# A change to a kernel

A Trainium2 kernel in raw Bass. Each change is traced through the code before it is run; then its result is given, and at the end why.

## The inputs

From the reference program:

~~~python
kernel_name = 'mk_adaln_d1_jaxref_r8_68e664'
_drawn_inputs = setup_inputs
def setup_inputs(seed: int=0):
    np.random.seed(seed)
    _w = jnp.asarray
    def _L0_attn_setup():
        import jax, jax.numpy as jnp
        import numpy as np
        N_HEADS = 16
        HIDDEN = 128
        HEAD_DIM = 64
        BSZ = 4
        SEQ = 128
        SCALE = HEAD_DIM ** (-0.5)
        key = jax.random.key(seed)
        k_x, k_q, k_k, k_v, k_o = jax.random.split(key, 5)
        s = HIDDEN ** (-0.5)
        return {'x': jax.random.normal(k_x, (BSZ, SEQ, HIDDEN), dtype=jnp.float32), 'wq': jax.random.normal(k_q, (N_HEADS * HEAD_DIM, HIDDEN), dtype=jnp.float32) * s, 'wk': jax.random.normal(k_k, (N_HEADS * HEAD_DIM, HIDDEN), dtype=jnp.float32) * s, 'wv': jax.random.normal(k_v, (N_HEADS * HEAD_DIM, HIDDEN), dtype=jnp.float32) * s, 'wo': jax.random.normal(k_o, (HIDDEN, N_HEADS * HEAD_DIM), dtype=jnp.float32) * s}
    _L0_attn_in = _L0_attn_setup()
    def _L0_ffn_setup():
        import jax, jax.numpy as jnp
        import numpy as np
        NUM_EXPERTS = 8
        TOP_K = 2
        ROUTE_SCALE = 1.0
        DIM = 128
        HID = 128
        B, S = (2, 512)
        key = jax.random.key(seed)
        ks = jax.random.split(key, 9)
        sc = 0.05
        return {'x': jax.random.normal(ks[0], (B, S, DIM), dtype=jnp.float32), 'gate_w': jax.random.normal(ks[1], (NUM_EXPERTS, DIM), dtype=jnp.float32) * sc, 'w1': jax.random.normal(ks[2], (NUM_EXPERTS, HID, DIM), dtype=jnp.float32) * sc, 'w2': jax.random.normal(ks[3], (NUM_EXPERTS, DIM, HID), dtype=jnp.float32) * sc, 'w3': jax.random.normal(ks[4], (NUM_EXPERTS, HID, DIM), dtype=jnp.float32) * sc, 'sw1': jax.random.normal(ks[5], (HID, DIM), dtype=jnp.float32) * sc, 'sw2': jax.random.normal(ks[6], (DIM, HID), dtype=jnp.float32) * sc, 'sw3': jax.random.normal(ks[7], (HID, DIM), dtype=jnp.float32) * sc, 'expert_bias': jnp.zeros((NUM_EXPERTS,), dtype=jnp.float32)}
    _L0_ffn_in = _L0_ffn_setup()
    _L0_c = _w((lambda *s: np.random.randn(*s).astype(np.float32) * 0.05)(1, 128))
    _L0_wmod = _w((lambda *s: np.random.randn(*s).astype(np.float32) * 0.05)(128, 6 * 128) * 128 ** (-0.5))
    _d = {'L0_attn_x': _L0_attn_in['x'], 'L0_attn_wq': _L0_attn_in['wq'], 'L0_attn_wk': _L0_attn_in['wk'], 'L0_attn_wv': _L0_attn_in['wv'], 'L0_attn_wo': _L0_attn_in['wo'], 'L0_ffn_gate_w': _L0_ffn_in['gate_w'], 'L0_ffn_w1': _L0_ffn_in['w1'], 'L0_ffn_w2': _L0_ffn_in['w2'], 'L0_ffn_w3': _L0_ffn_in['w3'], 'L0_ffn_sw1': _L0_ffn_in['sw1'], 'L0_ffn_sw2': _L0_ffn_in['sw2'], 'L0_ffn_sw3': _L0_ffn_in['sw3'], 'L0_ffn_expert_bias': _L0_ffn_in['expert_bias'], 'L0_c': _L0_c, 'L0_wmod': _L0_wmod}
    _x0 = _d['L0_attn_x']
    _d['L0_attn_x'] = jax.random.normal(jax.random.fold_in(jax.random.key(seed), 1), (1, 2048, 128), dtype=_x0.dtype)
    del _x0
    return _d
def setup_inputs(seed=0):
    import zlib
    import numpy as np
    out = dict(_drawn_inputs(seed))
    spreads = {'L0_ffn_expert_bias': (0.0, 0.8)}
    factors = {'L0_ffn_gate_w': 6.704,
     'L0_ffn_w1': 5.904,
     'L0_ffn_w2': 5.826,
     'L0_ffn_w3': 5.79,
     'L0_ffn_sw1': 8.0,
     'L0_ffn_sw2': 8.0,
     'L0_ffn_sw3': 8.0}
    for name, (base, spread) in spreads.items():
        noise = np.random.default_rng([zlib.crc32(name.encode()), seed]).standard_normal(out[name].shape)
        drawn = base * np.exp(spread * noise) if base else spread * noise
        out[name] = jnp.asarray(drawn.astype(out[name].dtype))
    for name, factor in factors.items():
        out[name] = (out[name] * factor).astype(out[name].dtype)
    return out
~~~

## The kernel

This version passes the check below. Parts that the changes do not touch are left out, as marked.

~~~python
from contextlib import ExitStack
import concourse.bass as bass
from concourse import mybir
F32 = mybir.dt.float32
F32R = mybir.dt.float32r
ALU = mybir.AluOpType
ACT = mybir.ActivationFunctionType
AX = mybir.AxisListType
P = 128
TOKENS, DIM = 2048, 128
HEADS, HEAD_DIM = 16, 64
BLOCKS = TOKENS // P
CHUNKS = HEADS
POSITIONS = P * CHUNKS
HALF = POSITIONS // 2
BANK = 512
TILES = CHUNKS
PAIRS = TILES // 2
UNITS = 2 * HEADS
EXPERTS, HID = 8, 128
SCALE = HEAD_DIM ** -0.5
EPS = 1e-5
PROBS = 8
PV_BANK, JOB_BANK, PEAK_BANK = 4, 5, 6
# ... lines 25 to 37 stand in the diff
READY_BLOCKS = 12
PROJECTIONS = [("q", 0), ("k", 0), ("k", 1), ("q", 1), ("v", 0), ("v", 1)]
def key_tile(kt):
    return kt // 8, kt % 8 // 2, kt % 2
def chunk_of(kt):
    half, pair, odd = key_tile(kt)
    return half * 8 + pair * 2 + odd
def side_jobs(half, sums=True, project=True, pairs=True, early=True, last_unit=False):
    places = [[] for _ in range(4 * PAIRS)]
    for place, (kind, i) in LONG_JOBS[half].items():
        if sums if kind in ("sum", "out") else pairs if kind == "shift" else project:
            places[place].append((kind, i))
    if pairs:
        for i in range(EARLY_PAIRS, PEAK_PAIRS):
            places[2 * (i - EARLY_PAIRS) + 1].append(("pair", i))
    if early:
        for i in range(EARLY_PAIRS):
            places[2 * (PEAK_PAIRS - EARLY_PAIRS + i) + 1].append(("pair", i))
    if project:
# ... lines 57 to 63 stand in the diff
            places[place].append(job)
    return [places[4 * step:4 * step + 4] for step in range(PAIRS)]
def build(nc, x, wq, wk, wv, wo, gate_w, w1, w2, w3, sw1, sw2, sw3, expert_bias, cond, wmod, out):
    with ExitStack() as ctx:
        def sb(name, shape, dt=F32):
            return ctx.enter_context(nc.sbuf_tensor(name, shape, dt))
        def sem(name):
            return ctx.enter_context(nc.semaphore(name))
# ... lines 72 to 82 left out
        k_hi = sb("k_hi", [P, 2, HALF], F32R)
        k_swap_hi = sb("k_swap_hi", [P, 2, HALF], F32R)
        d_hi = sb("d_hi", [P, 2, HALF], F32R)
# ... lines 86 to 92 stand in the diff
        minus_col = sb("minus_col", [P, 1])
        v_sb = sb("v_sb", [P, 2, CHUNKS * HEAD_DIM])
        probs = sb("probs", [P, PROBS, HALF])
# ... lines 96 to 102 stand in the diff
        ident = sb("ident", [P, P])
        ones = sb("ones", [P, P])
        eps = sb("eps", [P, 1])
# ... lines 106 to 120 left out
        earlier = sb("earlier", [P, EXPERTS, EXPERTS])
        ps = ctx.enter_context(nc.psum_tensor("ps", [P, 8, BANK], F32))
# ... lines 123 to 127 left out
        first_loaded = sem("first_loaded")
        x_loaded, cond_loaded, wmod_loaded = sem("x_loaded"), sem("cond_loaded"), sem("wmod_loaded")
        w_loaded = {n: sem(n + "_loaded") for n in ("wq", "wk", "wv", "wo", "ffn", "small")}
        consts, minus_ready, shifts_zero = sem("consts"), sem("minus_ready"), sem("shifts_zero")
        cond_exp, mod_ready, mod_psum = sem("cond_exp"), sem("mod_ready"), sem("mod_psum")
        ln_step, std_ready = sem("ln_step"), sem("std_ready")
        normed, normed_pool = sem("normed"), sem("normed_pool")
        folded = sem("folded")
        first_turned = sem("first_turned")
        turned = sem("turned")
        kept = sem("kept")
        warm, shift_ln_ready = sem("warm"), sem("shift_ln_ready")
        dve_chain = sem("dve_chain")
        head_copied = sem("head_copied")
        job_full, job_free = sem("job_full"), sem("job_free")
# ... lines 143 to 155 stand in the diff
        PROLOGUE_JOBS = len(PROJECTIONS) + 1
        def jobs_at(t):
            return PROLOGUE_JOBS if isinstance(t, int) and t == 0 else t * (2 * JOBS_PER_HEAD) + (PROLOGUE_JOBS - 1)
        class Job:
            def __init__(self, earlier, bank=JOB_BANK):
                self.earlier, self.full = earlier, earlier + 1
                self.ps = ps[:, bank, :]
        class Tail:
            def __init__(self, n):
                self.n, self.full = n, n + 1
                self.bank = PEAK_BANK + n % 2 if n < TAIL_PAIRED else PEAK_BANK + 1
                self.earlier = n - 1 if n < TAIL_PAIRED else n
# ... lines 168 to 178 stand in the diff
                for half in (0, 1):
                    final_head = last and p == 1
                    plan = side_jobs(half, sums=not (first and p == 0 and half == 0), project=not final_head,
# ... lines 182 to 192 stand in the diff
                                         for s in plan for pl in s for kind, _ in pl)
        LAST_SUM = Job(LAST_JOBS, PEAK_BANK + 1)
        TAIL = [("turn", 0), ("turn", 1), ("turn", 2), ("logits", 0), ("weights", 0), ("weights", 1), ("weights", 2),
# ... lines 196 to 237 left out
        def layernorm_apply(eng, src, dst, blocks):
            for b in blocks:
                eng.tensor_scalar(dst[:, b, :], src[:, b, :], mean_var[:, b, 0:1], rstd[:, b:b + 1],
                                  ALU.subtract, ALU.mult).then_inc(normed, 1)
# ... lines 242 to 264 left out
        weights_ready = sem("weights_ready")
        select_ready = sem("select_ready")
        bcast, bcast_kept = sem("bcast"), sem("bcast_kept")
        weighted_ready = sem("weighted_ready")
        ups, silued, inner_ready, inner_w_ready = sem("ups"), sem("silued"), sem("inner_ready"), sem("inner_w_ready")
        downs, out_ready = sem("downs"), sem("out_ready")
# ... lines 271 to 277 left out
        def spread(pe, m):
# ... lines 279 to 281 left out
            if e == 0:
                pe.wait_ge(tail_free, tail("weights", g).full)
# ... lines 284 to 290 left out
        def keep_spread(act, m):
# ... lines 292 to 298 left out
            act.copy(token_weight[n % 4], ps[:, n % 2, :]).then_inc(bcast_kept, 1)
        def weigh_tokens(pool, m):
# ... lines 301 to 307 left out
            pool.tensor_tensor(weighted[m % 2], hT[:, g * BANK:(g + 1) * BANK], token_weight[n % 4],
                               ALU.mult).then_inc(weighted_ready, 1)
        def ffn_pe(pe, tail_job, project):
# ... lines 311 to 322 left out
            for m in range(ITEMS):
# ... lines 324 to 330 left out
                if m == 0:
                    pe.wait_ge(o_copied, UNITS)
                if m == 1:
                    pe.wait_ge(job_free, LAST_JOBS)
                    pe.wait_ge(mid_ready, HEADS - 1)
# ... lines 336 to 342 stand in the diff
                    tail_job(*LATE_AFTER[m])
            down(ITEMS - 1)
        def gating_act(act, kind, i):
            job = tail(kind, i)
            act.wait_ge(tail_full, job.full)
            cols = slice(i * BANK, (i + 1) * BANK)
# ... lines 349 to 351 left out
            if kind == "logits":
                blocks = gating_blocks(i)
                act.activation(gate_exp[:, blocks[0]:blocks[-1] + 1, :],
                               job.ps[:, 0:len(blocks) * EXPERTS].rearrange("p (b e) -> p b e", e=EXPERTS), ACT.Exp,
                               scale=-1.0).then_inc(tail_free, 1)
            if kind == "weights":
                act.copy(weightT[:, cols], job.ps[0:LOW_ROW + EXPERTS, :]).then_inc(tail_free, 1)
# ... lines 359 to 374 left out
        def gate(dve, link, i):
            dve.wait_ge(tail_free, tail("logits", i).full)
# ... lines 377 to 394 left out
            dve.tensor_tensor(weight_nat[:, at, LOW_ROW:LOW_ROW + EXPERTS], gate_den[:, at], weight_hi[:, at, :],
                              ALU.subtract).then_inc(weights_ready, 1)
        def ffn_dve(dve, link):
# ... lines 398 to 404 left out
            for m in range(ITEMS):
# ... lines 406 to 409 left out
                if e == EXPERTS:
                    dve.tensor_tensor(inner_w[m % 2], silu_sb[m % 2], banks(m)[1], ALU.mult).then_inc(inner_ready, 1)
                    dve.wait_ge(inner_ready, m + 1)
                    dve.engine_nop().then_inc(inner_w_ready, 1)
                else:
                    dve.tensor_tensor(inner[m % 2], silu_sb[m % 2], banks(m)[1], ALU.mult).then_inc(inner_ready, 1)
                    dve.wait_ge(inner_ready, m + 1)
                    dve.tensor_tensor(inner_w[m % 2], inner[m % 2], token_weight[routed(m) % 4],
                                      ALU.mult).then_inc(inner_w_ready, 1)
                if m == LATE_STATS:
                    dve.wait_ge(mid_ready, HEADS)
# ... lines 421 to 429 left out
        def ffn_store(sp):
            for g in range(GROUPS):
                sp.wait_ge(out_ready, g + 1)
                sp.dma_start(out[0, g * BANK:(g + 1) * BANK, :].rearrange("(b p) d -> p b d", p=P),
                             x_out[g % 2].rearrange("p (b d) -> p b d", d=DIM)).then_inc(stored[g % 2], 16)
            for n in (0, 1):
                sp.wait_ge(stored[n], 16 * (GROUPS // 2))
        @block.sync
        def _(sp):
            sp.dma_start(x_in[:, 0, :], x[0, 0:P, :]).then_inc(first_loaded, 16)
            sp.dma_start(wmod_nat[:, 0:768], wmod).then_inc(wmod_loaded, 16)
# ... lines 441 to 444 left out
            sp.dma_start(x_in[:, 1:16, :], x[0, P:2048, :].rearrange("(b p) d -> p b d", p=P)).then_inc(x_loaded, 16)
            sp.dma_start(wv_nat.rearrange("p (b d) -> p b d", d=DIM),
                         wv.rearrange("(b p) d -> p b d", p=P)).then_inc(w_loaded["wv"], 16)
            sp.dma_start(wo_nat, wo.rearrange("h (c d) -> h c d", d=P)).then_inc(w_loaded["wo"], 16)
            sp.dma_start(gate_nat[:, :], gate_w).then_inc(w_loaded["small"], 16)
            sp.dma_start(bias_row[:, :], expert_bias.rearrange("(a e) -> a e", a=1)).then_inc(w_loaded["small"], 16)
            def send_shift(job, target_half):
                sp.wait_ge(job_free, job.full)
# ... lines 453 to 457 left out
            def swap(parity, i, src, dst, signal):
                cols = slice(i * BANK, (i + 1) * BANK)
                for at, to in ((HEAD_DIM, 0), (0, HEAD_DIM)):
                    sp.dma_start(dst[to:to + HEAD_DIM, parity, cols].bitcast(F32),
                                 src[at:at + HEAD_DIM, parity, cols].bitcast(F32)).then_inc(signal, 16)
# ... lines 463 to 471 stand in the diff
            sp.dma_start(w3_nat, w3.rearrange("e f d -> f e d")).then_inc(w_loaded["ffn"], 16)
            sp.dma_start(w2_nat, w2.rearrange("e d f -> d e f")).then_inc(w_loaded["ffn"], 16)
            sp.dma_start(sw1_nat, sw1).then_inc(w_loaded["ffn"], 16)
# ... lines 475 to 482 stand in the diff
                local = 0
                for p, half, head, unit, plan in units(t):
                    for places in plan:
                        for jobs in places:
                            for kind, i in jobs:
# ... lines 488 to 499 stand in the diff
            act.dma_start(cond_c[:, 0:1], cond.rearrange("a d -> d a")).then_inc(cond_loaded, 16)
            act.wait_ge(consts, 4)
# ... lines 502 to 504 left out
            act.activation(cond_c[:, 1:2], cond_c[:, 0:1], ACT.Exp, scale=-1.0).then_inc(cond_exp, 1)
# ... lines 506 to 521 left out
            def side(job, kind, i, parity):
                cols = slice(i * BANK, (i + 1) * BANK)
                if kind in ("q", "k"):
                    act.wait_ge(job_full, job.full)
                    act.copy((q_hi if kind == "q" else k_hi)[:, parity, cols], job.ps).then_inc(hi_ready, 1)
                    if kind == "k":
                        act.copy(k_raw[:, P + i * BANK:P + (i + 1) * BANK], job.ps).then_inc(raw_ready, 1)
# ... lines 529 to 546 stand in the diff
                if (kind, i) == ("pair", 0):
                    for n in range(len(FIRST_SETUP), len(FIRST_SETUP + SECOND_SETUP)):
                        keep_setup(n)
                    layernorm_root(act, range(1, BLOCKS), 2)
                    act.wait_ge(shift_ln_ready, 1)
                    for b in range(1, POOL_FROM):
                        act.activation(x_mid[:, b, :], x_in[:, b, :], ACT.Identity, scale=rstd[:, b:b + 1],
# ... lines 554 to 556 left out
                    act.activation(wo_nat, wo_nat, ACT.Copy, scale=mod[:, 2:3]).then_inc(folded, 1)
                    act.wait_ge(w_loaded["ffn"], 96)
                    act.activation(w2_nat, w2_nat, ACT.Copy, scale=mod[:, 5:6]).then_inc(folded, 1)
                    act.activation(sw2_nat, sw2_nat, ACT.Copy, scale=mod[:, 5:6]).then_inc(folded, 1)
                    act.activation(std[:, 0:1], eps[:, :], ACT.Exp)
                if kind == "pair":
                    for n in setup_after.get(i, []):
                        keep_setup(n)
                if kind == "v" and i == 0:
                    act.wait_ge(kept, len(SETUP))
# ... lines 567 to 576 stand in the diff
                    if half == 0 and not last_head:
                        copy_head(head + 1)
                    for step, places in enumerate(plan):
                        for place, jobs in enumerate(places):
                            if place < 2:
                                kt = 2 * step + place
                                act.wait_ge(scored, unit * TILES + (kt + 1))
                                if not (first and kt < PROBS):
                                    old = kt - PROBS
                                    if kt % 2 == 0:
                                        act.wait_ge(pv_done, unit * PAIRS + (old // 2 + 1))
                                    act.wait_ge(added, unit * (TILES - 1) + (adds(old % TILES)
                                                - (TILES - 1 if old < 0 else 0)))
                                act.activation(probs[:, kt % PROBS, :],
                                               ps[:, 2 * place:2 * place + 2, :].rearrange("p a b -> p (a b)"),
                                               ACT.Exp, scale=SCALE).then_inc(exped, 1)
# ... lines 593 to 611 stand in the diff
            keep_spread(act, 1)
            ffn_act(act)
        @block.gpsimd
        def _(pool):
            pool.memset(ident[:, :], 0.0).then_inc(consts, 1)
            pool.memset(ones[:, :], 1.0).then_inc(consts, 1)
# ... lines 618 to 622 left out
            pool.memset(earlier[:, :, :], 0.0).then_inc(consts, 1)
            pool.wait_ge(consts, 5)
            for e in range(1, EXPERTS):
                pool.memset(earlier[:, e, 0:e], 1.0).then_inc(consts, 1)
            pool.wait_ge(shift_ln_ready, 1)
            for b in range(POOL_FROM, BLOCKS):
                pool.tensor_scalar(x_mid[:, b, :], x_in[:, b, :], mean_var[:, b, 0:1], rstd[:, b:b + 1],
                                   ALU.subtract, ALU.mult).then_inc(normed_pool, 1)
            def add_tile(unit, half, kt):
                pool.wait_ge(exped, unit * TILES + (kt + 1))
                total = acc[:, half, :]
                if kt > 1:
                    pool.wait_ge(added, unit * (TILES - 1) + (kt - 1))
                pool.tensor_tensor(total, total if kt > 1 else probs[:, 0, :], probs[:, kt % PROBS, :],
                                   ALU.add).then_inc(added, 1)
            def body(t):
# ... lines 639 to 645 stand in the diff
        def _(dve):
            links = [0]
            def link(ins):
                links[0] += 1
                ins.then_inc(dve_chain, 1)
                dve.wait_ge(dve_chain, links[0])
# ... lines 652 to 654 left out
            dve.tensor_tensor(cond_c[:, 1:2], cond_c[:, 0:1], cond_c[:, 3:4], ALU.mult).then_inc(mod_psum, 1)
# ... lines 656 to 664 left out
            dve.tensor_scalar(h_head[:, :], ps[:, 4, 0:P], mod[:, 1:2], mod[:, 0:1],
                              ALU.mult, ALU.add).then_inc(head_copied, 1)
            gates = mod[:, 2:6:3]
            link(dve.tensor_scalar(mod_t[:, 0, :], gates, 0.0, None, ALU.is_ge))
            link(dve.tensor_scalar(mod_t[:, 1, :], mod_t[:, 0, :], 2.0, -1.0, ALU.mult, ALU.add))
            link(dve.tensor_tensor(mod_t[:, 2, :], mod_t[:, 1, :], gates, ALU.mult))
            link(dve.tensor_scalar(mod_t[:, 3, :], mod_t[:, 2, :], 0.25, None, ALU.max))
            dve.tensor_tensor(gates, mod_t[:, 3, :], mod_t[:, 1, :], ALU.mult).then_inc(mod_ready, 1)
            dve.wait_ge(consts, 3)
# ... lines 674 to 680 stand in the diff
                cols = slice(i * BANK, (i + 1) * BANK)
                dve.wait_ge(hi_ready, casts)
                dve.tensor_tensor(q_lo[:, parity, cols], job.ps, q_hi[:, parity, cols],
# ... lines 684 to 696 stand in the diff
                                  ALU.max).then_inc(peak_free, 1)
                if i == PEAK_PAIRS - 1:
# ... lines 699 to 701 left out
            def keep_shift(job, target_unit, target_half):
                dve.wait_ge(job_full, job.full)
                if not (isinstance(target_unit, int) and target_unit < 2):
                    dve.wait_ge(shift_ready, target_unit * 32 - 32)
                dve.tensor_copy(shift_sb[:, target_half, :], job.ps[0:8, 0:P]).then_inc(job_free, 1)
            def invert(part, job):
                n = BANK // INVERSES
# ... lines 709 to 721 stand in the diff
                dve.tensor_tensor(x_mid[:, at, :], job.ps[:, 0:DIM][:, None, :], x_in[:, at, :],
                                  ALU.add).then_inc(mid_ready, 1)
            jobs = 0
            for kind, i in PROLOGUE:
                if (kind, i) == ("pair", 0):
# ... lines 727 to 729 left out
                    link(dve.tensor_tensor(shift_ln[:, :], mean_var[:, :, 0], rstd[:, :], ALU.mult))
                    dve.tensor_scalar(shift_ln[:, :], shift_ln[:, :], -1.0, None, ALU.mult).then_inc(shift_ln_ready, 1)
                if kind == "pair":
                    pair(i % PEAK_PAIRS, i, i // PEAK_PAIRS, PEAK_BANK - i % 2 * 2)
                if kind == "q":
                    low_q(Job(jobs, PROLOGUE_BANKS[jobs]), i, 0, PROJECTIONS.index((kind, i)) + 1)
# ... lines 736 to 742 stand in the diff
            def body(t):
                local = 0
                for p, half, head, unit, plan in units(t):
                    last_unit = isinstance(t, int) and t == END_T and p == 1 and half == 1
                    if last_unit:
                        dve.wait_ge(mid_ready, READY_BLOCKS)
                        layernorm_stats(dve, link, x_mid, range(READY_BLOCKS))
                        layernorm_rstd(dve, link, range(READY_BLOCKS), 3)
                        layernorm_apply(dve, x_mid, x_in, range(READY_BLOCKS))
                        make_select(dve)
                        link(dve.memset(weight_nat, 0.0))
                    for places in plan:
                        for jobs in places:
                            for kind, i in jobs:
                                job = Job(jobs_at(t) + local)
                                if kind == "pair":
                                    target = unit + (1 if i >= EARLY_PAIRS else 2)
                                    pair(i, target * PEAK_PAIRS + i, target, PEAK_BANK)
                                if kind == "low q":
                                    low_q(Job(jobs_at(t) + (local - 1)), i, 1 - p,
                                          head * CASTS + (CASTS + PROJECTIONS.index(("q", i)) + 1))
# ... lines 764 to 770 stand in the diff
                                    scale_outputs(Job(jobs_at(t) + (local - 1)), unit, 1 - half)
                                if kind == "out":
                                    add_head(head - 1, job)
                                if kind == "shift":
                                    keep_shift(job, unit + 1, 1 - half)
                                if kind == "logits":
# ... lines 777 to 783 stand in the diff
            add_head(HEADS - 1, LAST_SUM)
            ffn_dve(dve, link)
        @block.tensor
        def _(pe):
# ... lines 788 to 832 left out
                mm = pe.matmul(ps[:, 5, i:i + 1], wmod_nat[:, i * P:(i + 1) * P], cond_c[:, 1:2], start=True, stop=True)
            mm.then_inc(mod_psum, 1)
# ... lines 835 to 841 stand in the diff
                    w = wqT if kind == "q" else wkT
                    for k in range(4):
                        at = i * BANK + k * P
# ... lines 845 to 849 left out
            def pair(i, pairs_earlier, target_head, target_parity, target_half, bank, banks_used=1):
# ... lines 851 to 859 left out
                cols = slice(stretch % 2 * BANK, (stretch % 2 + 1) * BANK)
# ... lines 861 to 865 left out
            def turn_shift(job, target_unit, head_before):
                pe.wait_ge(job_free, job.earlier)
# ... lines 868 to 871 left out
            def tail_job(kind, i):
                job = tail(kind, i)
                if job.n == 0:
                    pe.wait_ge(peak_free, UNITS * PEAK_PAIRS)
                if job.earlier > 0:
                    pe.wait_ge(tail_free, job.earlier)
# ... lines 878 to 892 left out
            def scores(p, half, head, unit, kt):
                slot = 2 * (kt % 2)
                chunks, k, odd = key_tile(kt)
                cols = slice(chunks * BANK + k * P, chunks * BANK + (k + 1) * P)
# ... lines 897 to 901 left out
                if not (first and kt < 2):
                    pe.wait_ge(exped, unit * TILES + (kt - 1))
                if kt == 0 and half == 0:
                    pe.wait_ge(swapped_d, head * D_SWAPS + D_SWAPS)
# ... lines 906 to 914 left out
                if kt < 2:
                    if kt == 0:
                        pe.wait_ge(shift_ready, unit * 32 + 32)
# ... lines 918 to 921 left out
            def weigh(p, unit, kt):
                if kt == 0 and not (isinstance(unit, int) and unit == 0):
                    pe.wait_ge(o_copied, unit)
                pe.wait_ge(exped, unit * TILES + (kt + 1))
# ... lines 926 to 932 left out
            def sum_unit(job, unit_done, half_done):
                pe.wait_ge(job_free, job.earlier)
                pe.wait_ge(added, unit_done * (TILES - 1) + (TILES - 1))
                for b in range(2):
                    at = slice(HEAD_DIM * b, HEAD_DIM * (b + 1))
                    mm = pe.matmul(job.ps[at, :], ones[:, 0:HEAD_DIM], acc[:, half_done, b * BANK:(b + 1) * BANK],
                                   start=True, stop=True, tile_position=(0, HEAD_DIM * b))
# ... lines 940 to 946 stand in the diff
                                       start=(half == 0 and k == 0), stop=(half == 1 and k == 3))
                mm.then_inc(out_full, 1)
            jobs = 0
            for kind, i in PROLOGUE:
# ... lines 951 to 961 left out
                job = Job(jobs, PROLOGUE_BANKS[jobs]) if kind in COUNTED else None
                if kind in ("q", "k", "v"):
                    side(job, kind, i, 1)
                if kind == "shift":
                    turn_shift(job, 0, None)
# ... lines 967 to 973 stand in the diff
            pe.wait_ge(job_free, PROLOGUE_JOBS)
            def body(t):
                local = 0
                for p, half, head, unit, plan in units(t):
                    first = isinstance(t, int) and t == 0 and p == 0 and half == 0
                    for step, places in enumerate(plan):
                        for place, jobs in enumerate(places):
                            if place < 2:
                                scores(p, half, head, unit, 2 * step + place)
                            elif step > 0:
                                weigh(p, unit, 2 * (step - 1) + place - 2)
                            elif not first:
                                weigh(p if half else 1 - p, unit - 1, TILES - 4 + place)
                            for kind, i in jobs:
                                job = Job(jobs_at(t) + local)
                                if kind in ("q", "k", "v"):
                                    side(job, kind, i, head + 2)
                                if kind == "pair" and i >= EARLY_PAIRS:
                                    pair(i, (unit + 1) * PEAK_PAIRS + i, head + half, p if half == 0 else 1 - p,
                                         1 - half, PEAK_BANK)
                                if kind == "pair" and i < EARLY_PAIRS:
                                    pair(i, (unit + 2) * PEAK_PAIRS + i, head + 1, 1 - p, half, PEAK_BANK)
                                if kind == "sum":
                                    sum_unit(job, unit - 1, 1 - half)
                                if kind == "out":
                                    project(head - 1, job)
                                if kind == "shift":
                                    turn_shift(job, unit + 1, head if half == 0 and not first else None)
# ... lines 1002 to 1008 stand in the diff
                tail_job(kind, i)
            spread(pe, 0)
            spread(pe, 1)
            pe.wait_ge(tail_free, TAIL_PAIRED)
            sum_unit(LAST_SUM, UNITS - 1, 1)
            ffn_pe(pe, tail_job, project)
# ... lines 1015 to 1017 left out
def kernel(**inputs):
# ... lines 1019 to 1024 left out
    for name in _INS:
        a = _np.ascontiguousarray(inputs[name])
        arrays[f"in_{name}_dram"] = a
        args.append(nc.dram_tensor(f"in_{name}_dram", a.shape, _mybir.dt.from_np(a.dtype), kind="ExternalInput").ap())
    for i, (shape, dtype) in enumerate(_OUTS):
        dt = _mybir.dt.from_np(_np.dtype(dtype))
        args.append(nc.dram_tensor(f"out_{i}_dram", shape, dt, kind="ExternalOutput").ap())
# ... lines 1032 to 1035 left out
~~~

## The check

Each version is built for the chip and then run in the instruction-level simulator with its race detector on. The run must end, and the outputs must be finite and agree with the reference within bounds. A version can fail by a data race, a semaphore race, a deadlock, NaN or inf, wrong values, a read of memory that it has not written, or a refusal by the build. The simulator fills memory that was never written with NaN and refuses most reads of bytes that still belong to an earlier tile. The race detector takes semaphore waits and drains, with what follows from them, as order. Queue order serves between TensorE's matmuls and transposes, except in the row-tile case below; on another engine it does not order a compute instruction's write after an earlier compute instruction's read, whatever the distance. It also counts as data races, when nothing orders them, two engines on one PSUM bank and 32-partition quadrant, reads included; two matmuls from different row tiles of one tiling mode into one bank and quadrant; and two Pool instructions in which different Q7 cores both read or both write the same 16 partitions, the cores being counted from each operand's start partition. A wait on an engine's compute instruction covers its earlier compute instructions. Most reads of SBUF or PSUM bytes last written under another tensor's name are refused, padding included.

## Change 1, to the kernel above

~~~diff
--- before.py
+++ after.py
@@ -25,13 +25,18 @@
 PEAK_PAIRS, STRETCHES = 16, 4
 EARLY_PAIRS = 4
 LONG_JOBS = (
-    {3: ("q", 0), 7: ("k", 0), 11: ("k", 1), 14: ("sum", 0), 23: ("out", 0), 25: ("shift", 0)},
-    {3: ("q", 1), 7: ("v", 0), 11: ("v", 1), 14: ("sum", 0), 25: ("shift", 0)},
+    {3: ("q", 0), 6: ("sum", 0), 15: ("k", 0), 19: ("k", 1), 23: ("out", 0), 25: ("shift", 0)},
+    {3: ("q", 1), 7: ("v", 0), 10: ("sum", 0), 23: ("v", 1), 25: ("shift", 0)},
 )
-LOW_PLACES = ({4: ("low q", 0), 8: ("step k", 0), 10: ("low k", 0), 12: ("step k", 1), 16: ("low k", 1)},
-              {4: ("low q", 1)})
+LOW_PLACES = (
+    {4: ("low q", 0), 16: ("step k", 0), 17: ("low k", 0), 20: ("step k", 1), 21: ("low k", 1)},
+    {4: ("low q", 1)},
+)
 INVERSES = 4
-SCALE_PLACES = {14: ("inv", 0), 15: ("inv", 1), 17: ("inv", 2), 18: ("inv", 3), 19: ("scale", 0)}
+SCALE_PLACES = (
+    {7: ("inv", 0), 8: ("inv", 1), 10: ("inv", 2), 11: ("inv", 3), 12: ("scale", 0)},
+    {10: ("inv", 0), 11: ("inv", 1), 14: ("inv", 2), 16: ("inv", 3), 17: ("scale", 0)},
+)
 COUNTED = ("q", "k", "v", "sum", "shift")
 JOBS_PER_HEAD = 10
 LAST_UNIT_JOBS = {8: ("turn", 0), 9: ("turn", 1), 10: ("turn", 2), 11: ("logits", 0)}
@@ -57,7 +62,7 @@
         for place, job in LOW_PLACES[half].items():
             places[place].append(job)
     if sums:
-        for place, job in SCALE_PLACES.items():
+        for place, job in SCALE_PLACES[half].items():
             places[place].append(job)
     if last_unit:
         for place, job in LAST_UNIT_JOBS.items():
@@ -86,7 +91,6 @@
         d_lo = sb("d_lo", [P, 2, HALF], F32R)
         d_swap_hi = sb("d_swap_hi", [P, 2, HALF], F32R)
         d_swap_lo = sb("d_swap_lo", [P, 2, HALF], F32R)
-        d_raw = sb("d_raw", [P, 2, BANK])
         k_raw = sb("k_raw", [P, P + HALF])
         shifts = sb("shifts", [P, 2, BANK], F32R)
         minus = sb("minus", [P, P], F32R)
@@ -96,7 +100,6 @@
         acc = sb("acc", [P, 2, HALF])
         oT = sb("oT", [P, 2, BANK])
         o_raw = sb("o_raw", [P, BANK])
-        inv_sum = sb("inv_sum", [P, BANK])
         w1T = sb("w1T", [P, EXPERTS + 1, HID])
         w3T = sb("w3T", [P, EXPERTS + 1, HID])
         w2T = sb("w2T", [P, EXPERTS + 1, DIM])
@@ -143,13 +146,13 @@
         peak_full, peak_free = sem("peak_full"), sem("peak_free")
         tail_full, tail_free = sem("tail_full"), sem("tail_free")
         hi_ready = sem("hi_ready")
-        raw_ready, d_hi_ready, d_lo_ready = sem("raw_ready"), sem("d_hi_ready"), sem("d_lo_ready")
+        raw_ready, step_ready, d_hi_ready = sem("raw_ready"), sem("step_ready"), sem("d_hi_ready")
         swapped_hi, swapped_d = sem("swapped_hi"), sem("swapped_d")
         peak_ready = sem("peak_ready")
         shift_ready = sem("shift_ready")
         scored, exped, pv_done, o_copied = sem("scored"), sem("exped"), sem("pv_done"), sem("o_copied")
         added = sem("added")
-        part_inverted, scaled = sem("part_inverted"), sem("scaled")
+        part_inverted = sem("part_inverted")
         out_full, mid_ready = sem("out_full"), sem("mid_ready")
         stored = [sem("stored0"), sem("stored1")]
         block = ctx.enter_context(nc.Block())
@@ -168,11 +171,9 @@
                 self.ps = ps[:, self.bank, :]
         def adds(kt):
             return max(1, kt)
-        def pairs_of_heads(eng, body):
-            body(0)
-            with eng.Fori(1, HEADS // 2 - 1) as t:
+        def pairs_of_heads(body):
+            for t in range(HEADS // 2):
                 body(t)
-            body(HEADS // 2 - 1)
         def units(t):
             first, last = (isinstance(t, int) and t == 0), (isinstance(t, int) and t == HEADS // 2 - 1)
             for p in (0, 1):
@@ -182,11 +183,10 @@
                                      pairs=not (final_head and half == 1), early=not final_head,
                                      last_unit=final_head and half == 1)
                     yield p, half, t * 2 + p, t * 4 + (2 * p + half), plan
-        PROLOGUE = PROJECTIONS[:3] + [("pair", i) for i in range(8)] + [("low k", 0), ("low k", 1)] \
-            + PROJECTIONS[3:4] \
+        PROLOGUE = PROJECTIONS[:3] + [("low k", 0), ("low k", 1)] + [("pair", i) for i in range(8)] + PROJECTIONS[3:4] \
             + [("pair", i) for i in range(8, PEAK_PAIRS)] + [("shift", 0)] + PROJECTIONS[4:] \
             + [("pair", i) for i in range(PEAK_PAIRS, PEAK_PAIRS + EARLY_PAIRS)]
-        PROLOGUE_BANKS = (6, 7, 3, 3, 3, 3, 3)
+        PROLOGUE_BANKS = (6, 4, 5, 3, 3, 3, 3)
         CASTS, SWAPS, D_SWAPS = 4, 64, 128
         END_T = HEADS // 2 - 1
         LAST_JOBS = jobs_at(END_T) + sum(kind in COUNTED for _, _, _, _, plan in units(END_T)
@@ -336,7 +336,7 @@
                 pe.matmul(banks(m)[0], w1T[:, e, :], rhs, start=True, stop=True)
                 pe.matmul(banks(m)[1], w3T[:, e, :], rhs, start=True, stop=True).then_inc(ups, 1)
                 if m == 1:
-                    project(HEADS - 1, LAST_SUM)
+                    project(HEADS - 1, Job(LAST_SUM.full, PEAK_BANK + 1))
                 if m >= 1:
                     down(m - 1)
                 if m in LATE_AFTER:
@@ -463,9 +463,11 @@
             def swap_hi(casts, i, parity):
                 sp.wait_ge(hi_ready, casts)
                 swap(parity, i, k_hi, k_swap_hi, swapped_hi)
-            def swap_d(ready, signal, i, parity, src, dst):
-                sp.wait_ge(signal, ready)
-                swap(parity, i, src, dst, swapped_d)
+            def swap_d(steps, job, i, parity):
+                sp.wait_ge(d_hi_ready, steps)
+                swap(parity, i, d_hi, d_swap_hi, swapped_d)
+                sp.wait_ge(job_free, job.full)
+                swap(parity, i, d_lo, d_swap_lo, swapped_d)
             for i in (0, 1):
                 swap_hi(2 + i, i, 0)
             sp.dma_start(w1_nat, w1.rearrange("e f d -> f e d")).then_inc(w_loaded["ffn"], 16)
@@ -475,8 +477,7 @@
             sp.dma_start(sw3_nat, sw3).then_inc(w_loaded["ffn"], 16)
             sp.dma_start(sw2_nat, sw2).then_inc(w_loaded["ffn"], 16)
             for i in (0, 1):
-                swap_d(i + 1, d_hi_ready, i, 0, d_hi, d_swap_hi)
-                swap_d(i + 1, d_lo_ready, i, 0, d_lo, d_swap_lo)
+                swap_d(i + 1, Job(1 + i), i, 0)
             sp.wait_ge(shifts_zero, 1)
             send_shift(Job(4), 0)
             def body(t):
@@ -488,12 +489,11 @@
                                 if kind == "k":
                                     swap_hi(head * CASTS + (CASTS + 2 + i), i, 1 - p)
                                 if kind == "low k":
-                                    swap_d(head * 2 + (3 + i), d_hi_ready, i, 1 - p, d_hi, d_swap_hi)
-                                    swap_d(head * 2 + (3 + i), d_lo_ready, i, 1 - p, d_lo, d_swap_lo)
+                                    swap_d(head * 2 + (3 + i), Job(jobs_at(t) + (local - 1)), i, 1 - p)
                                 if kind == "shift":
                                     send_shift(Job(jobs_at(t) + local), 1 - half)
                                 local += kind in COUNTED
-            pairs_of_heads(sp, body)
+            pairs_of_heads(body)
             ffn_store(sp)
         @block.scalar
         def _(act):
@@ -529,18 +529,19 @@
                 if kind == "v":
                     act.wait_ge(job_full, job.full)
                     act.copy(v_sb[:, parity, cols], job.ps).then_inc(job_free, 1)
-            def round_step(job, i, parity):
-                act.wait_ge(job_free, job.full)
-                act.copy(d_hi[:, parity, i * BANK:(i + 1) * BANK], d_raw[:, i, :]).then_inc(d_hi_ready, 1)
+            def round_step(job, i, parity, steps):
+                act.wait_ge(step_ready, steps)
+                act.copy(d_hi[:, parity, i * BANK:(i + 1) * BANK], job.ps).then_inc(d_hi_ready, 1)
             def copy_head(head):
                 if isinstance(head, int):
                     act.copy(h_head[:, :], hT[:, head * P:(head + 1) * P]).then_inc(head_copied, 1)
                 else:
                     act.copy(h_head[:, :], hT[:, bass.ds(head * P, P)]).then_inc(head_copied, 1)
-            def copy_pv(unit_done):
+            sums = []
+            def copy_pv(unit_done, sum_before):
                 act.wait_ge(pv_done, PAIRS * unit_done)
-                if not (isinstance(unit_done, int) and unit_done == 1):
-                    act.wait_ge(scaled, unit_done - 1)
+                if sum_before is not None:
+                    act.wait_ge(job_free, sum_before)
                 act.copy(o_raw[:, :], ps[:, PV_BANK, :]).then_inc(o_copied, 1)
             jobs = 0
             for kind, i in PROLOGUE:
@@ -567,10 +568,10 @@
                 if kind in COUNTED:
                     side(Job(jobs, PROLOGUE_BANKS[jobs]), kind, i, 0)
                 if kind == "low k":
-                    round_step(Job(1 + i), i, 0)
+                    round_step(Job(1 + i, PROLOGUE_BANKS[1 + i]), i, 0, i + 1)
                 jobs += kind in COUNTED
             def body(t):
-                local, k_jobs = 0, {}
+                local = 0
                 for p, half, head, unit, plan in units(t):
                     first = isinstance(t, int) and t == 0 and p == 0 and half == 0
                     last_head = isinstance(t, int) and t == END_T and p == 1
@@ -593,19 +594,19 @@
                             for kind, i in jobs:
                                 if kind in COUNTED:
                                     side(Job(jobs_at(t) + local), kind, i, 1 - p)
-                                if kind == "k":
-                                    k_jobs[i] = Job(jobs_at(t) + local)
                                 if kind == "low k":
-                                    round_step(k_jobs[i], i, 1 - p)
+                                    round_step(Job(jobs_at(t) + (local - 1)), i, 1 - p, head * 2 + (3 + i))
+                                if kind == "sum":
+                                    sums.append(jobs_at(t) + local + 1)
                                 if kind in ("turn", "logits"):
                                     gating_act(act, kind, i)
                                 local += kind in COUNTED
                         if step == 0 and not first:
-                            copy_pv(unit)
+                            copy_pv(unit, sums[-1] if sums else None)
                         if step == 1 and last_head and half == 1:
                             layernorm_root(act, range(READY_BLOCKS), 3)
-            pairs_of_heads(act, body)
-            copy_pv(UNITS)
+            pairs_of_heads(body)
+            copy_pv(UNITS, sums[-1])
             for kind, i in EPILOGUE:
                 gating_act(act, kind, i)
             keep_spread(act, 0)
@@ -639,7 +640,7 @@
                 for p, half, head, unit, plan in units(t):
                     for kt in range(1, TILES):
                         add_tile(unit, half, kt)
-            pairs_of_heads(pool, body)
+            pairs_of_heads(body)
             for m in range(ITEMS):
                 weigh_tokens(pool, m)
         @block.vector
@@ -674,7 +675,7 @@
             link(dve.tensor_tensor(minus_col[:, :], ident[:, 0:1], ident[:, HEAD_DIM:HEAD_DIM + 1], ALU.add))
             dve.tensor_scalar(minus[:, :], minus_col[:, 0:1].broadcast_to([P, P]), -1.0, None,
                               ALU.mult).then_inc(minus_ready, 1)
-            dve.tensor_scalar(k_raw[:, 0:P], ones[:, :], 0.0, None, ALU.mult)
+            link(dve.tensor_scalar(k_raw[:, 0:P], ones[:, :], 0.0, None, ALU.mult))
             dve.tensor_scalar(shifts[:, :, :].rearrange("p a b -> p (a b)"),
                               ones[:, 0:1].broadcast_to([P, 2 * BANK]), 0.0, None, ALU.mult).then_inc(shifts_zero, 1)
             def low_q(job, i, parity, casts):
@@ -684,13 +685,13 @@
                                   ALU.subtract).then_inc(job_free, 1)
             def step_k(job, i, copies):
                 dve.wait_ge(raw_ready, copies)
-                dve.tensor_tensor(d_raw[:, i, :], job.ps, k_raw[:, i * BANK:(i + 1) * BANK],
-                                  ALU.subtract).then_inc(job_free, 1)
-            def low_k(i, parity, steps):
+                dve.tensor_tensor(job.ps, job.ps, k_raw[:, i * BANK:(i + 1) * BANK],
+                                  ALU.subtract).then_inc(step_ready, 1)
+            def low_k(job, i, parity, steps):
                 cols = slice(i * BANK, (i + 1) * BANK)
                 dve.wait_ge(d_hi_ready, steps)
-                dve.tensor_tensor(d_lo[:, parity, cols], d_raw[:, i, :], d_hi[:, parity, cols],
-                                  ALU.subtract).then_inc(d_lo_ready, 1)
+                dve.tensor_tensor(d_lo[:, parity, cols], job.ps, d_hi[:, parity, cols],
+                                  ALU.subtract).then_inc(job_free, 1)
             def pair(i, pairs_earlier, target_unit, bank):
                 dve.wait_ge(peak_full, pairs_earlier + 1)
                 dve.tensor_reduce(peak_parts[:, :, i // STRETCHES, i % STRETCHES], ps[:, bank:bank + 2, :], AX.X,
@@ -709,13 +710,11 @@
                 cols = slice(part * n, (part + 1) * n)
                 if part == 0:
                     dve.wait_ge(job_full, job.full)
-                dve.reciprocal(inv_sum[:, cols], job.ps[:, cols]).then_inc(
-                    job_free if part == INVERSES - 1 else part_inverted, 1)
+                dve.reciprocal(job.ps[:, cols], job.ps[:, cols]).then_inc(part_inverted, 1)
             def scale_outputs(job, unit_done, half_done):
-                dve.wait_ge(part_inverted, unit_done * (INVERSES - 1))
-                dve.wait_ge(job_free, job.full)
+                dve.wait_ge(part_inverted, unit_done * INVERSES)
                 dve.wait_ge(o_copied, unit_done)
-                dve.tensor_tensor(oT[:, half_done, :], o_raw[:, :], inv_sum[:, :], ALU.mult).then_inc(scaled, 1)
+                dve.tensor_tensor(oT[:, half_done, :], o_raw[:, :], job.ps, ALU.mult).then_inc(job_free, 1)
             def add_head(head, job):
                 at = slice(head, head + 1) if isinstance(head, int) else bass.ds(head, 1)
                 dve.wait_ge(out_full, head + 1)
@@ -736,7 +735,7 @@
                 if kind == "k":
                     step_k(Job(jobs, PROLOGUE_BANKS[jobs]), i, i + 1)
                 if kind == "low k":
-                    low_k(i, 0, i + 1)
+                    low_k(Job(1 + i, PROLOGUE_BANKS[1 + i]), i, 0, i + 1)
                 if kind == "shift":
                     keep_shift(Job(jobs, PROLOGUE_BANKS[jobs]), 0, 0)
                 jobs += kind in COUNTED
@@ -764,7 +763,7 @@
                                 if kind == "step k":
                                     step_k(Job(jobs_at(t) + (local - 1)), i, head * 2 + (3 + i))
                                 if kind == "low k":
-                                    low_k(i, 1 - p, head * 2 + (3 + i))
+                                    low_k(Job(jobs_at(t) + (local - 1)), i, 1 - p, head * 2 + (3 + i))
                                 if kind == "inv":
                                     invert(i, Job(jobs_at(t) + (local - 1)))
                                 if kind == "scale":
@@ -777,7 +776,7 @@
                                     dve.wait_ge(consts, 5 + EXPERTS - 1)
                                     gate(dve, link, 0)
                                 local += kind in COUNTED
-            pairs_of_heads(dve, body)
+            pairs_of_heads(body)
             for part in range(INVERSES):
                 invert(part, LAST_SUM)
             scale_outputs(LAST_SUM, UNITS, 1)
@@ -835,7 +834,8 @@
             turn_weights(2)
             turn_weights(3)
             def side(job, kind, i, heads_copied):
-                pe.wait_ge(job_free, job.earlier)
+                if job.earlier >= len(set(PROLOGUE_BANKS)) - 1:
+                    pe.wait_ge(job_free, job.earlier)
                 if kind in ("q", "k"):
                     if kind == "q" and i == 0:
                         pe.wait_ge(head_copied, heads_copied)
@@ -940,7 +940,6 @@
                 mm.then_inc(job_full, 1)
             def project(head, job):
                 pe.wait_ge(job_free, job.earlier)
-                pe.wait_ge(scaled, head * 2 + 2)
                 for half in range(2):
                     for k in range(4):
                         mm = pe.matmul(job.ps[:, 0:DIM], oT[:, half, k * P:(k + 1) * P], wo2[:, 4 * half + k, :],
@@ -967,7 +966,9 @@
                 jobs += kind in COUNTED
                 if kind == "pair":
                     if i == 0:
-                        pe.wait_ge(job_free, 2)
+                        pe.wait_ge(job_free, 1)
+                    if i == 1:
+                        pe.wait_ge(job_free, 3)
                     pair(i % PEAK_PAIRS, i, 0, 0, i // PEAK_PAIRS, PEAK_BANK - i % 2 * 2, 2)
                     for n in setup_after.get(i, []):
                         turn_weights(n)
@@ -1002,7 +1003,7 @@
                                 if kind in ("turn", "logits"):
                                     tail_job(kind, i)
                                 local += kind in COUNTED
-            pairs_of_heads(pe, body)
+            pairs_of_heads(body)
             for kt in (TILES - 2, TILES - 1):
                 weigh(1, UNITS - 1, kt)
             for kind, i in EPILOGUE:
~~~

### Trace

1. Hunks in order.
- `LONG_JOBS`, `LOW_PLACES`, `SCALE_PLACES`: new places for sum, k, v, step, low, inv and scale; scale places now per half.
- Tensors `d_raw` and `inv_sum` go. Semaphores `scaled` and `d_lo_ready` go, `step_ready` comes.
- `pairs_of_heads`: `Fori` becomes a Python loop over t = 0..7.
- `PROLOGUE`: low k moves before the pairs; `PROLOGUE_BANKS` becomes (6, 4, 5, 3, 3, 3, 3).
- `ffn_pe`: the last project gets `Job(LAST_SUM.full, PEAK_BANK + 1)`.
- SP: `swap_d` waits on `d_hi_ready`, then `job_free`.
- ACT: `round_step` reads `job.ps`; `copy_pv` waits on `job_free` of the last sum.
- DVE: `link` on the `k_raw` zeroing; `step_k` and `invert` work in place in PSUM; `low_k` and `scale_outputs` free the job.
- PE: `side` skips its wait for early jobs; `project` drops `scaled`; pairs 0 and 1 wait on `job_free` 1 and 3.

2. Job numbering. Counted kinds per head: half 0 has q, sum, k, k, shift; half 1 has q, v, sum, v, shift; ten, equal to `JOBS_PER_HEAD`. `PROLOGUE_JOBS` = 7. Unit 0 has no sum, so t = 0 holds 19 jobs, ending at 26; `jobs_at(1)` = 20 + 6 = 26. It agrees. t = 2 starts at 46 = 26 + 20.

3. Does `local - 1` still name the right job? Half 0: q 3, low q 4, sum 6, inv 7, 8, 10, 11, scale 12, k0 15, step 16, low 17, k1 19, step 20, low 21, out 23 (not counted), shift 25. No counted kind falls between a job and its followers. Half 1: q 3, low q 4, v0 7, sum 10, inv 10, 11, 14, 16, scale 17, v1 23, shift 25. At place 10 sum comes from `LONG_JOBS`, appended before `SCALE_PLACES`, so inv 0 sees the incremented `local`. The final head has no q, k, v; inv still follows sum. SP uses the same `local - 1`. Closed.

4. k path in bank 5. ACT copies `k_hi`, then `k_raw` with `raw_ready`. DVE `step_k` waits `raw_ready`, so both ACT reads precede its in-place write. ACT `round_step` waits `step_ready` and writes `d_hi`; DVE `low_k` waits `d_hi_ready`, reads `job.ps` and `d_hi`, and increments `job_free`. The DVE read of its own PSUM write is ordered through ACT. Counts: prologue 1, 2, then head*2+3+i, so head 0 gives 3, 4 and head 14 gives 31, 32, the last ones. The Trainium skill allows VectorE one PSUM tensor input and 4-byte PSUM writes; each new operation has one PSUM input and the in-place outputs are the fp32 `ps`. Legal.

5. `k_raw`: step 0 reads columns 0..511, step 1 reads 512..1023; raw 0 writes 128..639, raw 1 writes 640..1151. Could raw 1 race with step 0 in the prologue, where k1 has no wait? The ranges are disjoint. The next head's raw 0 follows a PE job that waited for `low_k` 1, which follows step 1 on DVE. Columns 0..127 are zeroed on DVE and read there; the new `link` waits for that write.

6. Prologue banks. Jobs 0, 1, 2 go to banks 6, 4, 5, and `len(set(PROLOGUE_BANKS)) - 1` = 3, so they skip the wait. Who held banks 4 and 5? Bank 4 held the first head that DVE reads into `h_head` with `head_copied`; bank 5 held the mod columns. PE waits `head_copied` 1 in q0, before k0 and k1, and that covers earlier DVE instructions. The reads of mod fall in left-out lines 656 to 664 in the DVE block, before `h_head`. The banks of `turn_weights` are left out; no printed line places them in 4 or 5.

7. Release of those banks. DVE order is low_q, step 0, step 1, low_k 0, low_k 1, so `job_free` reads 1, 2, 3 from one engine. Pair 0 uses banks 6 and 7 and waits 1 (bank 6 free). Pair 1 uses 4 and 5 and waits 3. Job 3 (q1, bank 3) has earlier = 3 and waits 3. No mixed increments meet a wait: from there every job waits for all earlier frees. SP `swap_d(i + 1, Job(1 + i))` waits `job_free` 2 and 3, exactly low_k 0 and low_k 1.

8. Prologue cycle? ACT now does `round_step` before ("pair", 0), needing DVE steps, which need ACT raw copies made before. ACT later waits for 96 of the ffn loads; SP issues all six before `swap_d`. No cycle in the printed lines.

9. Sum and scale. `invert` waits `job_full` in part 0; `scale_outputs` waits `part_inverted` at unit * 4: unit 1 needs 4, unit 16 needs 64, the last needs 128 = 32 * 4. `scale_outputs` then frees the job, so PE cannot overwrite bank 5 before the inverses are read. `oT` for `project(head - 1)`: half 0 was scaled in unit 2*head - 1, half 1 at place 12 of the same unit as out at 23. The job's `earlier` counts that sum, so `job_free` replaces `scaled`. Can scale overwrite `oT` under an earlier project? `invert` waits for `job_full` of a later PE job, which covers the project.

10. `o_raw`: `copy_pv(unit, sums[-1])` runs at step 0. Unit 1: the list is empty, no prior reader. Unit 2: the entry is unit 1's sum, jobs_at + local + 1, its `full`; that scale read the copy made in unit 1. The final call uses unit 31's sum, the reader of the previous copy. Right in each case.

11. Does the earlier sum deadlock? PE at place 6 waits `added` = 15 * unit; Pool needs `exped` of the previous unit only, done by ACT before. k0 at place 15 waits scale, which waits `o_copied` = unit; ACT makes that after step 0, once `pv_done` 8 * unit is met by PE weighs at places 2 and 3. Place 17: ACT waits DVE's step at 16, DVE waits ACT's raw copy at 15, PE k1 at 19 waits `low_k`. In the last unit, gate at place 11 waits ACT logits, which need PE jobs up to place 11; the PE sum at 10 waits frees already due and `added` of the previous unit. No cycle.

12. `acc`, `d_lo`, `v_sb`. Pool rewrites an `acc` half one unit after its sum, after `exped`, which follows PE scores after the sum. `d_lo` of the other parity is written after the k `job_full`, which follows the old head's scores. SP reads `d_lo` after `job_free`; PE waits all 128 of `swapped_d` (2 chunks * 2 tensors * 2 DMAs * 16). v1 at place 23 is copied on ACT before the next unit's exps. Early pairs at 25..31 come after k1 at 19.

13. End. `Job(LAST_SUM.full, 7)` makes the last project wait `job_free` = LAST_JOBS + 1, which only the final scale brings. So bank 7 is read before being overwritten, and `oT` is complete.

14. Unrolling makes every t an int, as `job.earlier >= 3` needs; `first` and `last` still match t = 0 and 7 only. SBUF shrinks. Left-out lines that might use removed names cannot be checked; no printed line does.

15. No printed step fails. The riskiest new access is k1 and k0 landing in banks 5 and 4 without a `job_free` wait, closed by q0's `pe.wait_ge(head_copied, heads_copied)` and the `job_free` 3 wait before pair 1; the remaining doubt is unseen setup use of those banks. The forecast is a pass.

Verdict before the run: it passes the check (chance of passing: 85 in 100).

### Result

The version passed the check. It also gave the right result on a Trainium2 chip.

## Why change 1 passed

A near version failed with a data race:

~~~text
RaceCondition: Single-core race (core 0)
READ(k_raw) without proper synchronization with prior op WRITE(k_raw) which is DVE instruction #18, but this READ is only synchronized with DVE instructions through #16.
Prior Instruction I-4503 : DVE TensorScalarPtr out=[dt.float32@k_raw_set:[[1152, 128], [1, 128]]] in=[dt.float32@ones_set:[[128, 128], [1, 128]], 0] op0=AluOpType.mult reverse0=False op1=AluOpType.bypass reverse1=False apply_transpose=False is_tensor_scalar_addr=False is_scalar_tensor_tensor=False is_tensor_tensor_scan=False negate_second_output=False 
[cut]
~~~

From that version to this one:

~~~diff
--- before.py
+++ after.py
@@ -676,5 +676,5 @@
             dve.tensor_scalar(minus[:, :], minus_col[:, 0:1].broadcast_to([P, P]), -1.0, None,
                               ALU.mult).then_inc(minus_ready, 1)
-            dve.tensor_scalar(k_raw[:, 0:P], ones[:, :], 0.0, None, ALU.mult)
+            link(dve.tensor_scalar(k_raw[:, 0:P], ones[:, :], 0.0, None, ALU.mult))
             dve.tensor_scalar(shifts[:, :, :].rearrange("p a b -> p (a b)"),
                               ones[:, 0:1].broadcast_to([P, 2 * BANK]), 0.0, None, ALU.mult).then_inc(shifts_zero, 1)
~~~

Bank work aside, the version could most easily break at the zeros in `k_raw[:, 0:P]`. DVE writes them, and DVE reads them in the first `step_k`.

In the old kernel that write had no semaphore of its own. PE's `side` ran `pe.wait_ge(job_free, job.earlier)` before the first k job, so it waited for `low_q`'s `job_free`, a later DVE instruction. The order then ran through `job_full`, ACT's copies and `raw_ready` back to `step_k`.

The new guard `if job.earlier >= len(set(PROLOGUE_BANKS)) - 1:` compares with 3, so jobs 1 and 2 skip that wait and the chain is gone. `link(dve.tensor_scalar(k_raw[:, 0:P], ones[:, :], 0.0, None, ALU.mult))` replaces it with a `dve_chain` wait.

The near version lacks only this `link`. Its message names the multiply of `ones_set` into 128 columns of `k_raw_set` as the prior write, DVE instruction #18, with the read ordered only through #16. The printed part cuts off the reader; it is likely `step_k` of the first k job.

The deciding rule comes from the check: only waits and drains, with what follows from them, count as order between DVE instructions.

The in-place PSUM steps hold through `raw_ready`, `step_ready`, `d_hi_ready` and `job_free` on the k path, and through `job_full`, `part_inverted` and `job_free` for the inverses.

The trace in hindsight. The forecast was right. Step 5 reaches the deciding line: the new `link` orders the zeroing before the read. It does not say why the line became necessary; step 6 notes that jobs 0, 1 and 2 skip the `job_free` wait, but the two facts are never joined, and step 15 names only the banks as the risk. Recounted and correct: 19 jobs to reach 26, `part_inverted` 128, `swapped_d` 128, guard value 3. Steps 6, 8 and 14 leaned partly on left-out lines: setup use of banks 4 and 5, prologue waits, and removed names. The pass settles those doubts for the check, and the chip run gave the right result.

To carry over. When a change skips a cross-engine wait for early jobs, list every write that the wait also ordered indirectly, including one-time constants written and read on the same VectorE queue, and find the semaphore that now orders each.
